# A change to a kernel

A Trainium2 kernel in Tile for eight cores. Each change is traced through the code before it is run; then its result is given, and at the end why.

## The inputs

From the reference program:

~~~python
kernel_name = 'mk_adaln_ffn_d1_seqx_r4_4d2ea3'
~~~

The reference program's inputs, by name, type and shape, before any split over the cores:

~~~text
x: bfloat16 [8, 256, 512]
cond_2048: bfloat16 [8, 512]
L0_cond_W_emb: bfloat16 [512, 1024]
L0_cond_b_emb: bfloat16 [1024]
L0_cond_g_norm: bfloat16 [512]
L0_cond_W_qkv: bfloat16 [512, 1536]
L0_cond_g_q: bfloat16 [32]
L0_cond_g_k: bfloat16 [32]
L0_cond_W_out: bfloat16 [512, 512]
L0_ffn_w1: bfloat16 [1408, 512]
L0_ffn_w2: bfloat16 [512, 1408]
L0_ffn_w3: bfloat16 [1408, 512]
~~~

## The kernel

This version passes the check below.

~~~python
from concourse import mybir
from concourse.kernels.custom_comms.operand import get_peer_info
from concourse.libnrt import ArmIdentity
BF16 = mybir.dt.bfloat16
F16 = mybir.dt.float16
F32 = mybir.dt.float32
ALU = mybir.AluOpType
ACT = mybir.ActivationFunctionType
AX = mybir.AxisListType
ENG = mybir.EngineType
CORES = ("core_a", "core_b", "hbm")
GROUPS = [list(range(8))]
MAGIC = 1536.0
NW = 1408 * 512
PIECES = [(0, slice(0, 512)), (1, slice(0, 256)), (1, slice(256, 512))]
def input_shard_spec():
    return {
        "x": (CORES, None, None),
        "cond_2048": (CORES, None),
        "L0_ffn_w1": (CORES, None),
        "L0_ffn_w2": (CORES, None),
        "L0_ffn_w3": (CORES, None),
    }
def kernel(tc, ins, outs):
    nc = tc.nc
    x_d, cond_d = ins["x"], ins["cond_2048"]
    wemb_d, bemb_d, gn_d = ins["L0_cond_W_emb"], ins["L0_cond_b_emb"], ins["L0_cond_g_norm"]
    wqkv_d, gq_d, gk_d, wout_d = ins["L0_cond_W_qkv"], ins["L0_cond_g_q"], ins["L0_cond_g_k"], ins["L0_cond_W_out"]
    w1_d, w2_d, w3_d = ins["L0_ffn_w1"], ins["L0_ffn_w2"], ins["L0_ffn_w3"]
    out = outs[0]
    logical_pa = {a.logical: a.pa for a in (ArmIdentity(k, n=128) for k in range(128))}
    with tc.sbuf_pool(name="c", bufs=1) as cp, \
            tc.sbuf_pool(name="wk", bufs=2) as wk, \
            tc.psum_pool(name="pq", bufs=2) as pq, \
            tc.psum_pool(name="ps", bufs=2) as ps, \
            tc.psum_pool(name="pt", bufs=2) as pt, \
            tc.manual_schedule(engines={ENG.PE, ENG.Activation, ENG.DVE}):
        cvec = cp.tile([4, 128], BF16, name="cvec")
        nc.scalar.dma_start(out=cvec[:], in_=cond_d[0].rearrange("(a b) -> a b", b=128))
        x_sb = cp.tile([128, 2, 512], BF16, name="x_sb")
        nc.sync.dma_start(out=x_sb[:], in_=x_d[0].rearrange("(t p) d -> p t d", p=128))
        gvec = cp.tile([12, 128], BF16, name="gvec")
        nc.scalar.dma_start(out=gvec[0:4, :], in_=gn_d[:].rearrange("(a b) -> a b", b=128))
        nc.scalar.dma_start(out=gvec[4:12, :], in_=bemb_d[:].rearrange("(a b) -> a b", b=128))
        wemb = cp.tile([128, 4, 1024], BF16, name="wemb")
        we_r = wemb_d[:, :].rearrange("(b p) c -> p b c", p=128)
        for i in range(2):
            nc.sync.dma_start(out=wemb[:, :, i * 512:(i + 1) * 512], in_=we_r[:, :, i * 512:(i + 1) * 512])
        wqkv = cp.tile([128, 4, 1536], BF16, name="wqkv")
        wq_r = wqkv_d[:, :].rearrange("(b p) c -> p b c", p=128)
        def load_qk(h):
            for c in range(2):
                cs = slice(c * 512 + h * 256, c * 512 + h * 256 + 256)
                nc.sync.dma_start(out=wqkv[:, :, cs], in_=wq_r[:, :, cs])
        load_qk(0)
        w13s = cp.tile([88, 2, 2, 512], BF16, name="w13s")
        w2s = cp.tile([64, 1408], BF16, name="w2s")
        nc.sync.dma_start(out=w13s[:, 0], in_=w1_d[:, :].rearrange("(i p) d -> p i d", p=88))
        nc.sync.dma_start(out=w13s[:, 1], in_=w3_d[:, :].rearrange("(i p) d -> p i d", p=88))
        nc.sync.dma_start(out=w2s[:], in_=w2_d[:, :])
        load_qk(1)
        nc.sync.dma_start(out=wqkv[:, :, 1024:1536], in_=wq_r[:, :, 1024:1536])
        wout = cp.tile([128, 4, 512], BF16, name="wout")
        nc.sync.dma_start(out=wout[:], in_=wout_d[:, :].rearrange("(b p) c -> p b c", p=128))
        warm = cp.tile([128, 512], BF16, name="warm")
        nc.vector.memset(warm[:], 0.0)
        onesb = cp.tile([128, 128], BF16, name="onesb")
        nc.vector.memset(onesb[:], 1.0)
        ident = cp.tile([128, 128], BF16, name="ident")
        nc.gpsimd.affine_select(out=ident[:], in_=onesb[:], pattern=[[-1, 128]], compare_op=ALU.is_equal,
                                fill=0.0, base=0, channel_multiplier=1)
        qvec = cp.tile([2, 4, 32], BF16, name="qvec")
        nc.gpsimd.dma_start(out=qvec[0:1], in_=gq_d[None, None, :].broadcast_to([1, 4, 32]))
        nc.gpsimd.dma_start(out=qvec[1:2], in_=gk_d[None, None, :].broadcast_to([1, 4, 32]))
        ones = cp.tile([128, 128], F32, name="ones")
        nc.vector.memset(ones[:], 1.0)
        eps6 = cp.tile([128, 1], F32, name="eps6")
        nc.vector.memset(eps6[:], 1e-6)
        magic = cp.tile([128, 1], F32, name="magic")
        nc.vector.memset(magic[:], MAGIC)
        nmagic = cp.tile([128, 1], F32, name="nmagic")
        nc.vector.memset(nmagic[:], -MAGIC)
        ident16 = cp.tile([128, 128], F16, name="ident16")
        nc.gpsimd.tensor_copy(out=ident16[:], in_=ident[:])
        ind = cp.tile([128, 28], BF16, name="ind")
        nc.vector.memset(ind[:], 0.0)
        e4 = cp.tile([128, 4], BF16, name="e4")
        nc.vector.memset(e4[:], 1.0 / 32)
        e5 = cp.tile([128, 4], BF16, name="e5")
        nc.gpsimd.affine_select(out=e5[:], in_=e4[:], pattern=[[-32, 4]], compare_op=ALU.is_ge,
                                fill=0.0, base=0, channel_multiplier=1)
        nc.gpsimd.affine_select(out=ind[:, 12:16], in_=e5[:], pattern=[[32, 4]], compare_op=ALU.is_ge,
                                fill=0.0, base=31, channel_multiplier=-1)
        ones_big = cp.tile([16, 512], F16, name="ones_big")
        nc.vector.memset(ones_big[:], 1.0)
        bc = cp.tile([16, 4, 4, 32], F16, name="bc")
        nc.gpsimd.affine_select(out=bc[:].rearrange("p a b c -> p (a b) c"),
                                in_=ones_big[:].rearrange("p (a c) -> p a c", c=32),
                                pattern=[[-1, 16], [0, 32]],
                                compare_op=ALU.is_equal, fill=0.0, base=0, channel_multiplier=1)
        sums = cp.tile([128, 4], F32, name="sums")
        nc.vector.memset(sums[:], 0.0)
        v_sb = cp.tile([128, 2, 16, 33], BF16, name="v_sb")
        nc.gpsimd.memset(v_sb[:, :, :, 32:33], 1.0)
        nc.scalar.preload_act_table_set("natural_log_exp_and_others")
        def keep_warm(n, pool=None, tag="s"):
            w_ps = (pool or ps).tile([128, 512], F32, name="w_ps", tag=tag)
            for _ in range(n):
                nc.tensor.matmul(w_ps[:], lhsT=warm[:, 0:128], rhs=warm[:], start=True, stop=True)
        keep_warm(8)
        ssq = cp.tile([128, 2], F32, name="ssq")
        xr = cp.tile([128, 2, 512], BF16, name="xr")
        xrs = cp.tile([128, 2], F32, name="xrs")
        xln = cp.tile([128, 2], F32, name="xln")
        for t in range(2):
            junk = wk.tile([128, 512], BF16, name="junk", tag="junk")
            nc.scalar.activation(out=junk[:], in_=x_sb[:, t, :], func=ACT.Square, accum_out=ssq[:, t:t + 1])
        nc.scalar.activation(out=xln[:], in_=ssq[:], func=ACT.Ln, scale=1.0 / 512, bias=eps6[:])
        nc.scalar.activation(out=xrs[:], in_=xln[:], func=ACT.Exp, scale=-0.5)
        c_ps = pt.tile([128, 4], BF16, name="c_ps", tag="t")
        nc.tensor.transpose(c_ps[:], cvec[:], ident[0:4, 0:4])
        keep_warm(4)
        cond_b = cp.tile([128, 4], BF16, name="cond_b")
        nc.vector.tensor_copy(out=cond_b[:], in_=c_ps[:])
        xTa_ps = pt.tile([128, 3, 2, 128], BF16, name="xTa_ps", tag="t")
        xTb_ps = pt.tile([128, 2, 128], BF16, name="xTb_ps", tag="t")
        xT_ps = [xTa_ps[:, 0], xTa_ps[:, 1], xTa_ps[:, 2], xTb_ps[:]]
        xnT = cp.tile([128, 4, 256], BF16, name="xnT")
        for t in range(2):
            nc.vector.tensor_scalar(out=xr[:, t, :], in0=x_sb[:, t, :], scalar1=xrs[:, t:t + 1], scalar2=None,
                                    op0=ALU.mult)
            for b in range(4):
                nc.tensor.transpose(xT_ps[b][:, t, :], xr[:, t, b * 128:(b + 1) * 128], ident[:])
        ss_ps = pq.tile([128, 8], F32, name="ss_ps", tag="q")
        for c in range(8):
            for b in range(4):
                nc.tensor.matmul(ss_ps[:, c:c + 1], lhsT=wemb[:, b, c * 128:(c + 1) * 128],
                                 rhs=cond_b[:, b:b + 1], start=b == 0, stop=b == 3)
        g_ps = pq.tile([128, 12], BF16, name="g_ps", tag="q")
        nc.tensor.transpose(g_ps[:], gvec[:], ident[0:12, 0:12])
        gb = cp.tile([128, 12], F32, name="gb")
        nc.vector.tensor_copy(out=gb[:], in_=g_ps[:])
        ss = cp.tile([128, 8], F32, name="ss")
        nc.vector.tensor_tensor(out=ss[:], in0=ss_ps[:], in1=gb[:, 4:12], op=ALU.add)
        a_sc = cp.tile([128, 4], F32, name="a_sc")
        nc.vector.scalar_tensor_tensor(out=a_sc[:], in0=ss[:, 0:4], scalar=1.0, in1=gb[:, 0:4],
                                       op0=ALU.add, op1=ALU.mult)
        keep_warm(5)
        for b in range(3):
            nc.vector.tensor_scalar(out=xnT[:, b, :], in0=xT_ps[b].rearrange("p t c -> p (t c)"),
                                    scalar1=a_sc[:, b:b + 1], scalar2=ss[:, 4 + b:5 + b],
                                    op0=ALU.mult, op1=ALU.add)
        nc.scalar.activation(out=xnT[:, 3, :], in_=xT_ps[3].rearrange("p t c -> p (t c)"), func=ACT.Identity,
                             scale=a_sc[:, 3:4], bias=ss[:, 7:8])
        def abs_sum(eng, src, col):
            p, n = src.shape
            if eng is nc.scalar:
                junk2 = wk.tile([128, 1024], BF16, name="junk2", tag="junk2")
                nc.scalar.activation(out=junk2[0:p, 0:n], in_=src, func=ACT.Abs, accum_out=sums[0:p, col:col + 1])
            else:
                nc.vector.tensor_reduce(out=sums[0:p, col:col + 1], in_=src, axis=AX.X, op=ALU.add,
                                        apply_absolute_value=True)
        qk_ps, qk_sb, qkn_sb, rms, rstds, pTs, sq_sb, bc_pss = {}, {}, {}, {}, {}, {}, {}, {}
        o_tok = cp.tile([128, 2, 512], BF16, name="o_tok")
        oT = cp.tile([128, 4, 256], BF16, name="oT")
        def proj(g, h):
            if h == 0:
                qk_ps[g] = pq.tile([128, 512], F32, name="qk_ps", tag="q")
            for b in range(4):
                nc.tensor.matmul(qk_ps[g][:, h * 256:(h + 1) * 256],
                                 lhsT=wqkv[:, b, h * 512 + g * 128:h * 512 + (g + 1) * 128],
                                 rhs=xnT[:, b, :], start=b == 0, stop=b == 3)
        def evac(g, eng):
            qk_sb[g] = cp.tile([128, 512], BF16, name=f"qk_sb{g}")
            if eng is nc.scalar:
                nc.scalar.copy(out=qk_sb[g][:], in_=qk_ps[g][:])
            else:
                nc.vector.tensor_copy(out=qk_sb[g][:], in_=qk_ps[g][:])
        def squares(g, eng):
            sq_sb[g] = wk.tile([128, 512], BF16, name="sq", tag="sq")
            eng.tensor_tensor(out=sq_sb[g][:], in0=qk_sb[g][:], in1=qk_sb[g][:], op=ALU.mult)
        def sumsq(g):
            gg = g % 2
            if gg == 0:
                rms[g // 2] = pt.tile([16, 256], F32, name="rms_ps", tag="t")
            for h in range(2):
                o = 12 - 4 * (2 * h + gg)
                nc.tensor.matmul(rms[g // 2][:], lhsT=ind[:, o:o + 16], rhs=sq_sb[g][:, h * 256:(h + 1) * 256],
                                 start=(gg == 0 and h == 0), stop=(gg == 1 and h == 1))
        def rstd_of(half):
            rln = wk.tile([16, 256], F32, name="rln", tag="rln")
            nc.scalar.activation(out=rln[:], in_=rms[half][:], func=ACT.Ln, bias=eps6[0:16, :])
            rstd = cp.tile([16, 256], F16, name=f"rstd{half}")
            nc.scalar.activation(out=rstd[:], in_=rln[:], func=ACT.Exp, scale=-0.5)
            rstds[half] = rstd
        def vproj(t):
            v_ps2 = pq.tile([128, 512], F32, name="v_ps2", tag="q")
            for b in range(4):
                nc.tensor.matmul(v_ps2[:], lhsT=xnT[:, b, t * 128:(t + 1) * 128], rhs=wqkv[:, b, 1024:1536],
                                 start=b == 0, stop=b == 3)
            nc.vector.tensor_copy(out=v_sb[:, t, :, 0:32], in_=v_ps2[:].rearrange("p (h d) -> p h d", d=32))
        def spread(g):
            bc_ps = pq.tile([128, 512], F32, name="bc_ps", tag="q")
            bc_pss[g] = bc_ps
            for h in range(2):
                nc.tensor.matmul(bc_ps[:, h * 256:(h + 1) * 256],
                                 lhsT=bc[:, 2 * h + g % 2].rearrange("p a b -> p (a b)"), rhs=rstds[g // 2][:],
                                 start=True, stop=True)
        def qknorm(g):
            bc_ps = bc_pss[g]
            qkn = cp.tile([128, 512], BF16, name=f"qkn{g}")
            qkn_sb[g] = qkn
            nc.vector.scalar_tensor_tensor(out=qkn[:, 0:256], in0=qk_sb[g][:, 0:256], scalar=gqk[:, 0:1],
                                           in1=bc_ps[:, 0:256], op0=ALU.mult, op1=ALU.mult)
            nc.vector.tensor_tensor(out=qkn[:, 256:512], in0=qk_sb[g][:, 256:512], in1=bc_ps[:, 256:512],
                                    op=ALU.mult)
        def scores(g, pr):
            qkn = qkn_sb[g]
            s_ps = ps.tile([128, 2, 512], F32, name="s_ps", tag="s")
            for kt in range(2):
                for i in range(2):
                    r = 32 * (2 * pr + i)
                    nc.tensor.matmul(s_ps[:, i, kt * 256:(kt + 1) * 256],
                                     lhsT=qkn[r:r + 32, 256 + kt * 128:256 + (kt + 1) * 128],
                                     rhs=qkn[r:r + 32, 0:256], start=True, stop=True)
            pT = wk.tile([128, 2, 512], BF16, name="pT", tag="pT", bufs=4)
            nc.scalar.activation(out=pT[:], in_=s_ps[:], func=ACT.Exp)
            pTs[g, pr] = pT
        o_pss = {}
        def pv(g, pr):
            if pr == 0:
                o_pss[g] = pt.tile([128, 2, 4, 33], F32, name="o_ps", tag="t")
            o_ps = o_pss[g]
            for j in (2 * pr, 2 * pr + 1):
                pT = pTs[g, j // 2]
                for t in range(2):
                    for kt in range(2):
                        nc.tensor.matmul(o_ps[:, t, j, :],
                                         lhsT=pT[:, j % 2, kt * 256 + t * 128:kt * 256 + (t + 1) * 128],
                                         rhs=v_sb[:, kt, 4 * g + j, :], start=kt == 0, stop=kt == 1)
        def normalise(g):
            o_ps = o_pss[g]
            rc = wk.tile([128, 2, 4, 1], F32, name="rc", tag="rc")
            nc.vector.reciprocal(out=rc[:], in_=o_ps[:, :, :, 32:33])
            for t in range(2):
                nc.vector.tensor_tensor(
                    out=o_tok[:, t, g * 128:(g + 1) * 128].rearrange("p (j d) -> p j d", d=32),
                    in0=o_ps[:, t, :, 0:32], in1=rc[:, t].broadcast_to([128, 4, 32]), op=ALU.mult)
        def flip(g):
            oT_ps = pt.tile([128, 256], BF16, name="oT_ps", tag="t")
            for t in range(2):
                nc.tensor.transpose(oT_ps[:, t * 128:(t + 1) * 128], o_tok[:, t, g * 128:(g + 1) * 128], ident[:])
            nc.vector.tensor_copy(out=oT[:, g, :], in_=oT_ps[:])
        pay13 = [cp.tile([128, 2, 4, 88], BF16, name=f"pay13{i}") for i in range(2)]
        pay2 = cp.tile([128, 11, 64], BF16, name="pay2")
        wall13 = [cp.tile([128, 8, 2, 4, 88], BF16, name=f"wall13{i}") for i in range(2)]
        wall2 = cp.tile([128, 8, 11, 64], BF16, name="wall2")
        mean = cp.tile([128, 4], F32, name="mean")
        nmean = cp.tile([128, 4], F32, name="nmean")
        rmean = cp.tile([128, 4], F32, name="rmean")
        mine = cp.tile([128, 4], F32, name="mine")
        every = cp.tile([128, 8, 4], F32, name="every")
        wqs = {}
        def send_sums():
            tot_ps = pt.tile([128, 4], F32, name="tot_ps", tag="t")
            nc.tensor.matmul(tot_ps[:], lhsT=ones[:], rhs=sums[:], start=True, stop=True)
            nc.vector.tensor_copy(out=mine[:, 0:3], in_=tot_ps[:, 0:3])
            nc.vector.tensor_tensor(out=mine[:, 3:4], in0=tot_ps[:, 3:4], in1=mine[:, 2:3], op=ALU.add)
            with tc.collective(replica_groups=GROUPS, shared_outs=[every[:]], sems=1) as cc:
                inc = cc.remote_dma_broadcast_einops(every[:], mine[:], remote_sem=cc.sems[0],
                                                     repeat="R p f -> S p R f")
                cc.wait_inc(cc.sems[0], inc, acquire=[every[:]])
        def means():
            nc.vector.tensor_reduce(out=mean[:], in_=every[:].rearrange("p r f -> p f r"), axis=AX.X, op=ALU.add)
            nc.vector.tensor_scalar(out=mean[:], in0=mean[:], scalar1=1.0 / NW, scalar2=1e-5, op0=ALU.mult,
                                    op1=ALU.max)
            nc.vector.tensor_scalar(out=nmean[:], in0=mean[:], scalar1=-1.0, scalar2=None, op0=ALU.mult)
            nc.vector.reciprocal(out=rmean[:], in_=mean[:])
        def wquant13(i):
            wcl = wk.tile([88, 2, 512], BF16, name="wcl", tag="wcl")
            wq = wk.tile([88, 2, 512], F16, name="wq", tag="wq")
            for w in range(2):
                nc.vector.tensor_scalar(out=wcl[:, w], in0=w13s[:, w, i], scalar1=mean[0:88, w:w + 1],
                                        scalar2=nmean[0:88, w:w + 1], op0=ALU.min, op1=ALU.max)
                nc.gpsimd.tensor_scalar(out=wq[:, w], in0=wcl[:, w], scalar1=rmean[0:88, w:w + 1],
                                        scalar2=MAGIC, op0=ALU.mult, op1=ALU.add)
            wqs[i] = wq
        def wflip13(i, eng):
            wt_ps = pt.tile([128, 2, 4, 88], F16, name="wt_ps", tag="t")
            for w in range(2):
                for b in range(4):
                    nc.tensor.transpose(wt_ps[:, w, b, :], wqs[i][:, w, b * 128:(b + 1) * 128], ident16[0:88, 0:88])
            dst, src = (z[:].rearrange("p w b c -> p (w b c)") for z in (pay13[i], wt_ps))
            if eng is nc.scalar:
                nc.scalar.activation(out=dst, in_=src, func=ACT.Identity, bias=nmagic[:])
            else:
                nc.vector.tensor_scalar(out=dst, in0=src, scalar1=MAGIC, scalar2=None, op0=ALU.subtract)
        def wquant2():
            wcl2 = cp.tile([64, 1408], BF16, name="wcl2")
            wq2 = cp.tile([64, 2, 8, 88], F16, name="wq2")
            nc.vector.tensor_scalar(out=wcl2[:], in0=w2s[:], scalar1=mean[0:64, 3:4], scalar2=nmean[0:64, 3:4],
                                    op0=ALU.min, op1=ALU.max)
            for i in range(2):
                nc.gpsimd.tensor_scalar(out=wq2[:, i], in0=wcl2[:].rearrange("p (r i c) -> p i r c", i=2, c=88)[:, i],
                                        scalar1=rmean[0:64, 3:4], scalar2=MAGIC, op0=ALU.mult, op1=ALU.add)
            wqs[2] = wq2
        def wflip2():
            wt_ps = pt.tile([128, 11, 64], F16, name="wt2_ps", tag="t")
            src = wqs[2][:].rearrange("p i r c -> p (i r c)")
            for j in range(11):
                nc.tensor.transpose(wt_ps[:, j, :], src[:, j * 128:(j + 1) * 128], ident16[0:64, 0:64])
            nc.scalar.activation(out=pay2[:].rearrange("p j c -> p (j c)"),
                                 in_=wt_ps[:].rearrange("p j c -> p (j c)"), func=ACT.Identity, bias=nmagic[:])
        def send_weights():
            with tc.collective(replica_groups=GROUPS, shared_outs=[w[:] for w in (*wall13, wall2)], sems=3) as cc:
                incs = []
                for k, (dst, src) in enumerate(zip((*wall13, wall2), (*pay13, pay2))):
                    d = dst[:].rearrange("p r j c -> p r (j c)") if k == 2 else dst[:].rearrange("p r w b c -> p r (w b c)")
                    s = src[:].rearrange("p j c -> p (j c)") if k == 2 else src[:].rearrange("p w b c -> p (w b c)")
                    incs.append(cc.remote_dma_broadcast_einops(d, s, remote_sem=cc.sems[k],
                                                               repeat="R p f -> S p R f"))
                for k, dst in enumerate((*wall13, wall2)):
                    cc.wait_inc(cc.sems[k], incs[k], acquire=[dst[:]])
        abs_sum(nc.scalar, w13s[:, 0].rearrange("p i d -> p (i d)"), 0)
        abs_sum(nc.vector, w13s[:, 1].rearrange("p i d -> p (i d)"), 1)
        proj(0, 0)
        proj(0, 1)
        evac(0, nc.scalar)
        squares(0, nc.vector)
        proj(1, 0)
        proj(1, 1)
        evac(1, nc.scalar)
        abs_sum(nc.vector, w2s[:, 0:704], 2)
        squares(1, nc.vector)
        abs_sum(nc.scalar, w2s[:, 704:1408], 3)
        sumsq(0)
        proj(2, 0)
        proj(2, 1)
        sumsq(1)
        rstd_of(0)
        evac(2, nc.vector)
        squares(2, nc.gpsimd)
        q_ps = pt.tile([128, 2], BF16, name="q_ps", tag="t")
        nc.tensor.transpose(q_ps[:], qvec[:].rearrange("p a b -> p (a b)"), ident[0:2, 0:2])
        gq_b = cp.tile([128, 2], F32, name="gq_b")
        nc.vector.tensor_copy(out=gq_b[:], in_=q_ps[:])
        gqk = cp.tile([128, 1], F32, name="gqk")
        nc.vector.scalar_tensor_tensor(out=gqk[:], in0=gq_b[:, 0:1], scalar=32 ** -0.5, in1=gq_b[:, 1:2],
                                       op0=ALU.mult, op1=ALU.mult)
        send_sums()
        proj(3, 0)
        proj(3, 1)
        evac(3, nc.scalar)
        squares(3, nc.gpsimd)
        spread(0)
        qknorm(0)
        spread(1)
        scores(0, 0)
        qknorm(1)
        scores(0, 1)
        sumsq(2)
        vproj(0)
        means()
        scores(1, 0)
        sumsq(3)
        rstd_of(1)
        vproj(1)
        wquant13(0)
        scores(1, 1)
        spread(2)
        qknorm(2)
        pv(0, 0)
        pv(0, 1)
        scores(2, 0)
        spread(3)
        qknorm(3)
        normalise(0)
        wflip13(0, nc.scalar)
        wquant13(1)
        scores(2, 1)
        flip(0)
        pv(1, 0)
        pv(1, 1)
        keep_warm(1, pq, "q")
        scores(3, 0)
        normalise(1)
        wflip13(1, nc.vector)
        keep_warm(1, pq, "q")
        scores(3, 1)
        wquant2()
        flip(1)
        pv(2, 0)
        pv(2, 1)
        keep_warm(2, pq, "q")
        normalise(2)
        flip(2)
        pv(3, 0)
        keep_warm(3, pq, "q")
        pv(3, 1)
        wflip2()
        send_weights()
        keep_warm(2, pq, "q")
        normalise(3)
        flip(3)
        fins = [cp.tile([128, cs.stop - cs.start], BF16, name=f"fin{k}") for k, (_, cs) in enumerate(PIECES)]
        st = [dict(), dict()]
        def outproj(t):
            tk = slice(t * 128, (t + 1) * 128)
            y_ps = pq.tile([128, 512], F32, name="y_ps", tag="q")
            for g in range(4):
                nc.tensor.matmul(y_ps[:], lhsT=oT[:, g, tk], rhs=wout[:, g, :], start=g == 0, stop=g == 3)
                if g == 0:
                    for g2 in range(3):
                        nc.tensor.matmul(y_ps[:, g2 * 128:(g2 + 1) * 128], lhsT=oT[:, g2, tk], rhs=ident[:],
                                         start=False, stop=False, skip_group_check=True)
                if g == 2:
                    nc.tensor.matmul(y_ps[:, 384:512], lhsT=oT[:, 3, tk], rhs=ident[:],
                                     start=False, stop=False, skip_group_check=True)
            st[t].update(y=y_ps)
        def yquant(t):
            y_ps = st[t]["y"]
            am = wk.tile([128, 1], F32, name="am", tag="am")
            nc.vector.tensor_reduce(out=am[:], in_=y_ps[:], axis=AX.X, op=ALU.max, apply_absolute_value=True)
            dq = wk.tile([128, 1], F32, name="dq", tag="dq")
            nc.vector.tensor_scalar(out=dq[:], in0=am[:], scalar1=1e-5, scalar2=1.0 / 127, op0=ALU.max, op1=ALU.mult)
            sc = wk.tile([128, 1], F32, name="sc", tag="sc")
            nc.vector.reciprocal(out=sc[:], in_=dq[:])
            yq = wk.tile([128, 512], F16, name="yq", tag="yq")
            nc.scalar.activation(out=yq[:], in_=y_ps[:], func=ACT.Identity, scale=sc[:], bias=magic[:])
            c13 = wk.tile([128, 2], F32, name="c13", tag="c13")
            nc.vector.tensor_scalar(out=c13[:], in0=mean[:, 0:2], scalar1=dq[:], scalar2=None, op0=ALU.mult)
            st[t].update(c13=c13, yq=yq)
        def yflip(t):
            yq = st[t]["yq"]
            yT_ps = pt.tile([128, 4, 128], F16, name="yT_ps", tag="t")
            for b in range(4):
                nc.tensor.transpose(yT_ps[:, b, :], yq[:, b * 128:(b + 1) * 128], ident16[:])
            xq = wk.tile([128, 4, 128], BF16, name="xq", tag="xq")
            nc.vector.tensor_scalar(out=xq[:], in0=yT_ps[:], scalar1=MAGIC, scalar2=127.0,
                                    op0=ALU.subtract, op1=ALU.min)
            hh = wk.tile([128, 1408], F32, name="hh", tag="hh")
            hm = wk.tile([128, 4], F32, name="hm", tag="hm")
            st[t].update(xq=xq, hh=hh, hm=hm)
        def up(t, c):
            s = st[t]
            c13, xq, hh, hm = s["c13"], s["xq"], s["hh"], s["hm"]
            rs = slice(4 * (c % 2), 4 * (c % 2) + 4)
            h_ps = ps.tile([128, 2, 512], F32, name="h_ps", tag="s")
            for w in range(2):
                for b in range(4):
                    nc.tensor.matmul(h_ps[:, w, 0:352].rearrange("p (r c) -> p r c", r=4), lhsT=xq[:, b, :],
                                     rhs=wall13[c // 2][:, rs, w, b, :], start=b == 0, stop=b == 3)
            sg = wk.tile([128, 352], F32, name="sg", tag="sg")
            nc.scalar.activation(out=sg[:], in_=h_ps[:, 0, 0:352], func=ACT.Silu, scale=c13[:, 0:1])
            cs = slice(c * 352, (c + 1) * 352)
            nc.vector.tensor_tensor(out=hh[:, cs], in0=h_ps[:, 1, 0:352], in1=sg[:], op=ALU.mult)
            nc.vector.tensor_reduce(out=hm[:, c:c + 1], in_=hh[:, cs], axis=AX.X, op=ALU.max,
                                    apply_absolute_value=True)
        def hquant(t, split):
            s = st[t]
            c13, hh, hm = s["c13"], s["hh"], s["hm"]
            ha = wk.tile([128, 1], F32, name="ha", tag="ha")
            nc.vector.tensor_reduce(out=ha[:], in_=hm[:], axis=AX.X, op=ALU.max)
            hs = wk.tile([128, 1], F32, name="hs", tag="hs")
            nc.vector.tensor_scalar(out=hs[:], in0=ha[:], scalar1=c13[:, 1:2], scalar2=1e-5, op0=ALU.mult, op1=ALU.max)
            hr = wk.tile([128, 1], F32, name="hr", tag="hr")
            nc.vector.reciprocal(out=hr[:], in_=hs[:])
            hf = wk.tile([128, 1], F32, name="hf", tag="hf")
            nc.vector.tensor_scalar(out=hf[:], in0=hr[:], scalar1=127.0, scalar2=c13[:, 1:2], op0=ALU.mult, op1=ALU.mult)
            hq = wk.tile([128, 1408], F16, name="hq", tag="hq")
            nc.scalar.activation(out=hq[:, split:1408], in_=hh[:, split:1408], func=ACT.Identity, scale=hf[:],
                                 bias=magic[:])
            if split:
                nc.vector.tensor_scalar(out=hq[:, 0:split], in0=hh[:, 0:split], scalar1=hf[:], scalar2=MAGIC,
                                        op0=ALU.mult, op1=ALU.add)
            ho = wk.tile([128, 1], F32, name="ho", tag="ho")
            nc.vector.tensor_scalar(out=ho[:], in0=hs[:], scalar1=1.0 / 127, scalar2=mean[:, 3:4],
                                    op0=ALU.mult, op1=ALU.mult)
            hT = wk.tile([128, 11, 128], BF16, name="hT", tag="hT")
            s.update(hq=hq, ho=ho, hT=hT)
        def hflip(t, lo, hi):
            hq, hT = st[t]["hq"], st[t]["hT"]
            hT_ps = pt.tile([128, 4, 128], F16, name="hT_ps", tag="t")
            for j in range(lo, hi):
                nc.tensor.transpose(hT_ps[:, j - lo, :], hq[:, j * 128:(j + 1) * 128], ident16[:])
            nc.vector.tensor_scalar(out=hT[:, lo:hi, :], in0=hT_ps[:, 0:hi - lo, :], scalar1=MAGIC,
                                    scalar2=127.0, op0=ALU.subtract, op1=ALU.min)
        def down(t, lo, hi, cs=slice(0, 512)):
            if lo == 0:
                st[t]["o2", cs.start] = pq.tile([128, 512], F32, name="o2_ps", tag="q")
            rs = slice(cs.start // 64, cs.stop // 64)
            for j in range(lo, hi):
                nc.tensor.matmul(st[t]["o2", cs.start][:, cs].rearrange("p (r c) -> p r c", c=64),
                                 lhsT=st[t]["hT"][:, j, :], rhs=wall2[:, rs, j, :], start=j == 0, stop=j == 10)
        def finish(k):
            t, cs = PIECES[k]
            nc.vector.scalar_tensor_tensor(out=fins[k][:], in0=st[t]["o2", cs.start][:, cs], scalar=st[t]["ho"][:],
                                           in1=x_sb[:, t, cs], op0=ALU.mult, op1=ALU.add)
        outproj(0)
        yquant(0)
        outproj(1)
        keep_warm(4)
        yflip(0)
        yquant(1)
        up(0, 0)
        yflip(1)
        up(0, 1)
        up(0, 2)
        up(0, 3)
        up(1, 0)
        hquant(0, 704)
        up(1, 1)
        up(1, 2)
        hflip(0, 0, 4)
        hflip(0, 4, 8)
        up(1, 3)
        hflip(0, 8, 11)
        down(0, 0, 11)
        hquant(1, 896)
        finish(0)
        hflip(1, 0, 4)
        hflip(1, 4, 8)
        down(1, 0, 4, PIECES[1][1])
        hflip(1, 8, 11)
        down(1, 4, 11, PIECES[1][1])
        finish(1)
        down(1, 0, 11, PIECES[2][1])
        finish(2)
        gats = [cp.tile([128, 8, cs.stop - cs.start], BF16, name=f"gat{k}") for k, (_, cs) in enumerate(PIECES)]
        with tc.collective(replica_groups=GROUPS, shared_outs=[g[:] for g in gats], sems=len(PIECES)) as cc:
            for arm in tc.SwitchCoreId([ENG.Pool, ENG.SP], n=128):
                rank = arm.logical % 8
                base = arm.logical - rank
                root = logical_pa[base]
                if rank == 0:
                    cc.wait_entry_barrier(synchronizes=[g[:] for g in gats])
                for k, (t, cs) in enumerate(PIECES):
                    if rank:
                        peer = get_peer_info(arm.pa, root)
                        cc.remote_dma(gats[k][:, rank, :], fins[k][:], remote_sem=cc.sems[k], pid=peer.peer_pid,
                                      routing_id=peer.peer_routing_id, dma_engine_mask=peer.peer_dma_mask)
                    else:
                        ot = out[:, t * 128:(t + 1) * 128, cs].rearrange("r p d -> p r d")
                        nc.sync.dma_start(out=ot[:, 0, :], in_=fins[k][:])
                        inc = sum(get_peer_info(logical_pa[base + r], root).peer_dma_mask.bit_count()
                                  for r in range(1, 8))
                        cc.wait_inc(cc.sems[k], inc, acquire=[gats[k][:]])
                        nc.sync.dma_start(out=ot[:, 1:8, :], in_=gats[k][:, 1:8, :])
~~~

## The check

Each version is built for the chip and then run in the instruction-level simulator with its race detector on. The run must end, and the outputs must be finite and agree with the reference within bounds. A version can fail by a data race, a semaphore race, a deadlock, NaN or inf, wrong values, a read of memory that it has not written, or a refusal by the build. The simulator fills memory that was never written with NaN and refuses most reads of bytes that still belong to an earlier tile. Tile gives a tile its slot at its first write; tiles of one tag take their slots in the order in which the code first writes them, while other ready work may be reordered; a deadlock over slots is found when the kernel is built. The race detector takes semaphore waits and drains, with what follows from them, as order. Queue order serves between TensorE's matmuls and transposes, except in the row-tile case below; on another engine it does not order a compute instruction's write after an earlier compute instruction's read, whatever the distance. It also counts as data races, when nothing orders them, two engines on one PSUM bank and 32-partition quadrant, reads included; two matmuls from different row tiles of one tiling mode into one bank and quadrant; and two Pool instructions in which different Q7 cores both read or both write the same 16 partitions, the cores being counted from each operand's start partition. A wait on an engine's compute instruction covers its earlier compute instructions. Most reads of SBUF or PSUM bytes last written under another tensor's name are refused, padding included.

## Change 1, to the kernel above

~~~diff
--- before.py
+++ after.py
@@ -1,3 +1,4 @@
+from contextlib import ExitStack
 from concourse import mybir
 from concourse.kernels.custom_comms.operand import get_peer_info
 from concourse.libnrt import ArmIdentity
@@ -12,7 +13,7 @@
 GROUPS = [list(range(8))]
 MAGIC = 1536.0
 NW = 1408 * 512
-PIECES = [(0, slice(0, 512)), (1, slice(0, 256)), (1, slice(256, 512))]
+PIECES = [(0, slice(0, 256)), (0, slice(256, 512)), (1, slice(0, 256)), (1, slice(256, 512))]
 def input_shard_spec():
     return {
         "x": (CORES, None, None),
@@ -29,7 +30,7 @@
     w1_d, w2_d, w3_d = ins["L0_ffn_w1"], ins["L0_ffn_w2"], ins["L0_ffn_w3"]
     out = outs[0]
     logical_pa = {a.logical: a.pa for a in (ArmIdentity(k, n=128) for k in range(128))}
-    with tc.sbuf_pool(name="c", bufs=1) as cp, \
+    with ExitStack() as stack, tc.sbuf_pool(name="c", bufs=1) as cp, \
             tc.sbuf_pool(name="wk", bufs=2) as wk, \
             tc.psum_pool(name="pq", bufs=2) as pq, \
             tc.psum_pool(name="ps", bufs=2) as ps, \
@@ -52,11 +53,11 @@
             for c in range(2):
                 cs = slice(c * 512 + h * 256, c * 512 + h * 256 + 256)
                 nc.sync.dma_start(out=wqkv[:, :, cs], in_=wq_r[:, :, cs])
-        load_qk(0)
         w13s = cp.tile([88, 2, 2, 512], BF16, name="w13s")
         w2s = cp.tile([64, 1408], BF16, name="w2s")
         nc.sync.dma_start(out=w13s[:, 0], in_=w1_d[:, :].rearrange("(i p) d -> p i d", p=88))
         nc.sync.dma_start(out=w13s[:, 1], in_=w3_d[:, :].rearrange("(i p) d -> p i d", p=88))
+        load_qk(0)
         nc.sync.dma_start(out=w2s[:], in_=w2_d[:, :])
         load_qk(1)
         nc.sync.dma_start(out=wqkv[:, :, 1024:1536], in_=wq_r[:, :, 1024:1536])
@@ -145,6 +146,8 @@
         a_sc = cp.tile([128, 4], F32, name="a_sc")
         nc.vector.scalar_tensor_tensor(out=a_sc[:], in0=ss[:, 0:4], scalar=1.0, in1=gb[:, 0:4],
                                        op0=ALU.add, op1=ALU.mult)
+        q_ps = pq.tile([128, 2], BF16, name="q_ps", tag="q")
+        nc.tensor.transpose(q_ps[:], qvec[:].rearrange("p a b -> p (a b)"), ident[0:2, 0:2])
         keep_warm(5)
         for b in range(3):
             nc.vector.tensor_scalar(out=xnT[:, b, :], in0=xT_ps[b].rearrange("p t c -> p (t c)"),
@@ -152,6 +155,11 @@
                                     op0=ALU.mult, op1=ALU.add)
         nc.scalar.activation(out=xnT[:, 3, :], in_=xT_ps[3].rearrange("p t c -> p (t c)"), func=ACT.Identity,
                              scale=a_sc[:, 3:4], bias=ss[:, 7:8])
+        gq_b = cp.tile([128, 2], F32, name="gq_b")
+        nc.vector.tensor_copy(out=gq_b[:], in_=q_ps[:])
+        gqk = cp.tile([128, 1], F32, name="gqk")
+        nc.vector.scalar_tensor_tensor(out=gqk[:], in0=gq_b[:, 0:1], scalar=32 ** -0.5, in1=gq_b[:, 1:2],
+                                       op0=ALU.mult, op1=ALU.mult)
         def abs_sum(eng, src, col):
             p, n = src.shape
             if eng is nc.scalar:
@@ -193,12 +201,14 @@
             rstd = cp.tile([16, 256], F16, name=f"rstd{half}")
             nc.scalar.activation(out=rstd[:], in_=rln[:], func=ACT.Exp, scale=-0.5)
             rstds[half] = rstd
+        v_pss = {}
         def vproj(t):
-            v_ps2 = pq.tile([128, 512], F32, name="v_ps2", tag="q")
+            v_pss[t] = pq.tile([128, 512], F32, name="v_ps2", tag="q")
             for b in range(4):
-                nc.tensor.matmul(v_ps2[:], lhsT=xnT[:, b, t * 128:(t + 1) * 128], rhs=wqkv[:, b, 1024:1536],
+                nc.tensor.matmul(v_pss[t][:], lhsT=xnT[:, b, t * 128:(t + 1) * 128], rhs=wqkv[:, b, 1024:1536],
                                  start=b == 0, stop=b == 3)
-            nc.vector.tensor_copy(out=v_sb[:, t, :, 0:32], in_=v_ps2[:].rearrange("p (h d) -> p h d", d=32))
+        def vevac(t):
+            nc.vector.tensor_copy(out=v_sb[:, t, :, 0:32], in_=v_pss[t][:].rearrange("p (h d) -> p h d", d=32))
         def spread(g):
             bc_ps = pq.tile([128, 512], F32, name="bc_ps", tag="q")
             bc_pss[g] = bc_ps
@@ -214,43 +224,38 @@
                                            in1=bc_ps[:, 0:256], op0=ALU.mult, op1=ALU.mult)
             nc.vector.tensor_tensor(out=qkn[:, 256:512], in0=qk_sb[g][:, 256:512], in1=bc_ps[:, 256:512],
                                     op=ALU.mult)
-        def scores(g, pr):
+        def scores(g, t):
             qkn = qkn_sb[g]
-            s_ps = ps.tile([128, 2, 512], F32, name="s_ps", tag="s")
+            s_ps = ps.tile([128, 2, 2, 2, 128], F32, name="s_ps", tag="s")
             for kt in range(2):
                 for i in range(2):
-                    r = 32 * (2 * pr + i)
-                    nc.tensor.matmul(s_ps[:, i, kt * 256:(kt + 1) * 256],
-                                     lhsT=qkn[r:r + 32, 256 + kt * 128:256 + (kt + 1) * 128],
-                                     rhs=qkn[r:r + 32, 0:256], start=True, stop=True)
-            pT = wk.tile([128, 2, 512], BF16, name="pT", tag="pT", bufs=4)
-            nc.scalar.activation(out=pT[:], in_=s_ps[:], func=ACT.Exp)
-            pTs[g, pr] = pT
-        o_pss = {}
-        def pv(g, pr):
-            if pr == 0:
-                o_pss[g] = pt.tile([128, 2, 4, 33], F32, name="o_ps", tag="t")
-            o_ps = o_pss[g]
-            for j in (2 * pr, 2 * pr + 1):
-                pT = pTs[g, j // 2]
-                for t in range(2):
-                    for kt in range(2):
-                        nc.tensor.matmul(o_ps[:, t, j, :],
-                                         lhsT=pT[:, j % 2, kt * 256 + t * 128:kt * 256 + (t + 1) * 128],
-                                         rhs=v_sb[:, kt, 4 * g + j, :], start=kt == 0, stop=kt == 1)
-        def normalise(g):
-            o_ps = o_pss[g]
-            rc = wk.tile([128, 2, 4, 1], F32, name="rc", tag="rc")
-            nc.vector.reciprocal(out=rc[:], in_=o_ps[:, :, :, 32:33])
-            for t in range(2):
-                nc.vector.tensor_tensor(
-                    out=o_tok[:, t, g * 128:(g + 1) * 128].rearrange("p (j d) -> p j d", d=32),
-                    in0=o_ps[:, t, :, 0:32], in1=rc[:, t].broadcast_to([128, 4, 32]), op=ALU.mult)
-        def flip(g):
-            oT_ps = pt.tile([128, 256], BF16, name="oT_ps", tag="t")
-            for t in range(2):
-                nc.tensor.transpose(oT_ps[:, t * 128:(t + 1) * 128], o_tok[:, t, g * 128:(g + 1) * 128], ident[:])
-            nc.vector.tensor_copy(out=oT[:, g, :], in_=oT_ps[:])
+                    for pr in range(2):
+                        r = 32 * (2 * pr + i)
+                        nc.tensor.matmul(s_ps[:, pr, i, kt, :], lhsT=qkn[r:r + 32, 256 + kt * 128:256 + (kt + 1) * 128],
+                                         rhs=qkn[r:r + 32, t * 128:(t + 1) * 128], start=True, stop=True)
+            pT = wk.tile([128, 4, 2, 128], BF16, name="pT", tag="pT", bufs=4)
+            nc.scalar.activation(out=pT[:].rearrange("p j k q -> p (j k q)"),
+                                 in_=s_ps[:].rearrange("p a b k q -> p (a b k q)"), func=ACT.Exp)
+            pTs[g, t] = pT
+        o_pss, oT_pss = {}, {}
+        def pv(g, t):
+            o_ps = o_pss[g, t] = pt.tile([128, 4, 33], F32, name="o_ps", tag="t")
+            for j in range(4):
+                for kt in range(2):
+                    nc.tensor.matmul(o_ps[:, j, :], lhsT=pTs[g, t][:, j, kt, :], rhs=v_sb[:, kt, 4 * g + j, :],
+                                     start=kt == 0, stop=kt == 1)
+        def normalise(g, t):
+            o_ps = o_pss[g, t]
+            rc = wk.tile([128, 4, 1], F32, name="rc", tag="rc")
+            nc.vector.reciprocal(out=rc[:], in_=o_ps[:, :, 32:33])
+            nc.vector.tensor_tensor(
+                out=o_tok[:, t, g * 128:(g + 1) * 128].rearrange("p (j d) -> p j d", d=32),
+                in0=o_ps[:, :, 0:32], in1=rc[:].broadcast_to([128, 4, 32]), op=ALU.mult)
+        def flip(t, gs):
+            oT_ps = pt.tile([128, 2, 128], BF16, name="oT_ps", tag="t")
+            for k, g in enumerate(gs):
+                nc.tensor.transpose(oT_ps[:, k, :], o_tok[:, t, g * 128:(g + 1) * 128], ident[:])
+            nc.vector.tensor_copy(out=oT[:, gs[0]:gs[-1] + 1, t * 128:(t + 1) * 128], in_=oT_ps[:, 0:len(gs), :])
         pay13 = [cp.tile([128, 2, 4, 88], BF16, name=f"pay13{i}") for i in range(2)]
         pay2 = cp.tile([128, 11, 64], BF16, name="pay2")
         wall13 = [cp.tile([128, 8, 2, 4, 88], BF16, name=f"wall13{i}") for i in range(2)]
@@ -282,7 +287,8 @@
             for w in range(2):
                 nc.vector.tensor_scalar(out=wcl[:, w], in0=w13s[:, w, i], scalar1=mean[0:88, w:w + 1],
                                         scalar2=nmean[0:88, w:w + 1], op0=ALU.min, op1=ALU.max)
-                nc.gpsimd.tensor_scalar(out=wq[:, w], in0=wcl[:, w], scalar1=rmean[0:88, w:w + 1],
+                eng = nc.vector if (i, w) == (0, 0) else nc.gpsimd
+                eng.tensor_scalar(out=wq[:, w], in0=wcl[:, w], scalar1=rmean[0:88, w:w + 1],
                                         scalar2=MAGIC, op0=ALU.mult, op1=ALU.add)
             wqs[i] = wq
         def wflip13(i, eng):
@@ -309,114 +315,30 @@
             src = wqs[2][:].rearrange("p i r c -> p (i r c)")
             for j in range(11):
                 nc.tensor.transpose(wt_ps[:, j, :], src[:, j * 128:(j + 1) * 128], ident16[0:64, 0:64])
-            nc.scalar.activation(out=pay2[:].rearrange("p j c -> p (j c)"),
-                                 in_=wt_ps[:].rearrange("p j c -> p (j c)"), func=ACT.Identity, bias=nmagic[:])
-        def send_weights():
-            with tc.collective(replica_groups=GROUPS, shared_outs=[w[:] for w in (*wall13, wall2)], sems=3) as cc:
-                incs = []
-                for k, (dst, src) in enumerate(zip((*wall13, wall2), (*pay13, pay2))):
-                    d = dst[:].rearrange("p r j c -> p r (j c)") if k == 2 else dst[:].rearrange("p r w b c -> p r (w b c)")
-                    s = src[:].rearrange("p j c -> p (j c)") if k == 2 else src[:].rearrange("p w b c -> p (w b c)")
-                    incs.append(cc.remote_dma_broadcast_einops(d, s, remote_sem=cc.sems[k],
-                                                               repeat="R p f -> S p R f"))
-                for k, dst in enumerate((*wall13, wall2)):
-                    cc.wait_inc(cc.sems[k], incs[k], acquire=[dst[:]])
-        abs_sum(nc.scalar, w13s[:, 0].rearrange("p i d -> p (i d)"), 0)
-        abs_sum(nc.vector, w13s[:, 1].rearrange("p i d -> p (i d)"), 1)
-        proj(0, 0)
-        proj(0, 1)
-        evac(0, nc.scalar)
-        squares(0, nc.vector)
-        proj(1, 0)
-        proj(1, 1)
-        evac(1, nc.scalar)
-        abs_sum(nc.vector, w2s[:, 0:704], 2)
-        squares(1, nc.vector)
-        abs_sum(nc.scalar, w2s[:, 704:1408], 3)
-        sumsq(0)
-        proj(2, 0)
-        proj(2, 1)
-        sumsq(1)
-        rstd_of(0)
-        evac(2, nc.vector)
-        squares(2, nc.gpsimd)
-        q_ps = pt.tile([128, 2], BF16, name="q_ps", tag="t")
-        nc.tensor.transpose(q_ps[:], qvec[:].rearrange("p a b -> p (a b)"), ident[0:2, 0:2])
-        gq_b = cp.tile([128, 2], F32, name="gq_b")
-        nc.vector.tensor_copy(out=gq_b[:], in_=q_ps[:])
-        gqk = cp.tile([128, 1], F32, name="gqk")
-        nc.vector.scalar_tensor_tensor(out=gqk[:], in0=gq_b[:, 0:1], scalar=32 ** -0.5, in1=gq_b[:, 1:2],
-                                       op0=ALU.mult, op1=ALU.mult)
-        send_sums()
-        proj(3, 0)
-        proj(3, 1)
-        evac(3, nc.scalar)
-        squares(3, nc.gpsimd)
-        spread(0)
-        qknorm(0)
-        spread(1)
-        scores(0, 0)
-        qknorm(1)
-        scores(0, 1)
-        sumsq(2)
-        vproj(0)
-        means()
-        scores(1, 0)
-        sumsq(3)
-        rstd_of(1)
-        vproj(1)
-        wquant13(0)
-        scores(1, 1)
-        spread(2)
-        qknorm(2)
-        pv(0, 0)
-        pv(0, 1)
-        scores(2, 0)
-        spread(3)
-        qknorm(3)
-        normalise(0)
-        wflip13(0, nc.scalar)
-        wquant13(1)
-        scores(2, 1)
-        flip(0)
-        pv(1, 0)
-        pv(1, 1)
-        keep_warm(1, pq, "q")
-        scores(3, 0)
-        normalise(1)
-        wflip13(1, nc.vector)
-        keep_warm(1, pq, "q")
-        scores(3, 1)
-        wquant2()
-        flip(1)
-        pv(2, 0)
-        pv(2, 1)
-        keep_warm(2, pq, "q")
-        normalise(2)
-        flip(2)
-        pv(3, 0)
-        keep_warm(3, pq, "q")
-        pv(3, 1)
-        wflip2()
-        send_weights()
-        keep_warm(2, pq, "q")
-        normalise(3)
-        flip(3)
+            nc.vector.tensor_scalar(out=pay2[:].rearrange("p j c -> p (j c)"),
+                                    in0=wt_ps[:].rearrange("p j c -> p (j c)"), scalar1=MAGIC, scalar2=None,
+                                    op0=ALU.subtract)
+        walls = (*wall13, wall2)
+        def send_weight(cc, k):
+            dst, src = walls[k], (*pay13, pay2)[k]
+            pat = "p r j c -> p r (j c)" if k == 2 else "p r w b c -> p r (w b c)"
+            inc = cc.remote_dma_broadcast_einops(dst[:].rearrange(pat), src[:].rearrange(pat.replace(" r", "")),
+                                                 remote_sem=cc.sems[k], repeat="R p f -> S p R f")
+            cc.wait_inc(cc.sems[k], inc, acquire=[dst[:]])
         fins = [cp.tile([128, cs.stop - cs.start], BF16, name=f"fin{k}") for k, (_, cs) in enumerate(PIECES)]
         st = [dict(), dict()]
-        def outproj(t):
+        def outproj(t, g):
             tk = slice(t * 128, (t + 1) * 128)
-            y_ps = pq.tile([128, 512], F32, name="y_ps", tag="q")
-            for g in range(4):
-                nc.tensor.matmul(y_ps[:], lhsT=oT[:, g, tk], rhs=wout[:, g, :], start=g == 0, stop=g == 3)
-                if g == 0:
-                    for g2 in range(3):
-                        nc.tensor.matmul(y_ps[:, g2 * 128:(g2 + 1) * 128], lhsT=oT[:, g2, tk], rhs=ident[:],
-                                         start=False, stop=False, skip_group_check=True)
-                if g == 2:
-                    nc.tensor.matmul(y_ps[:, 384:512], lhsT=oT[:, 3, tk], rhs=ident[:],
-                                     start=False, stop=False, skip_group_check=True)
-            st[t].update(y=y_ps)
+            if g == 0:
+                st[t]["y"] = pq.tile([128, 512], F32, name="y_ps", tag="q")
+            y_ps = st[t]["y"]
+            if g == 3:
+                nc.tensor.matmul(y_ps[:, 384:512], lhsT=oT[:, 3, tk], rhs=ident[:], start=False, stop=False,
+                                 skip_group_check=True)
+            nc.tensor.matmul(y_ps[:], lhsT=oT[:, g, tk], rhs=wout[:, g, :], start=g == 0, stop=g == 3)
+            if g < 3:
+                nc.tensor.matmul(y_ps[:, g * 128:(g + 1) * 128], lhsT=oT[:, g, tk], rhs=ident[:],
+                                 start=False, stop=False, skip_group_check=True)
         def yquant(t):
             y_ps = st[t]["y"]
             am = wk.tile([128, 1], F32, name="am", tag="am")
@@ -426,7 +348,11 @@
             sc = wk.tile([128, 1], F32, name="sc", tag="sc")
             nc.vector.reciprocal(out=sc[:], in_=dq[:])
             yq = wk.tile([128, 512], F16, name="yq", tag="yq")
-            nc.scalar.activation(out=yq[:], in_=y_ps[:], func=ACT.Identity, scale=sc[:], bias=magic[:])
+            if t == 0:
+                nc.vector.tensor_scalar(out=yq[:], in0=y_ps[:], scalar1=sc[:], scalar2=MAGIC, op0=ALU.mult,
+                                        op1=ALU.add)
+            else:
+                nc.scalar.activation(out=yq[:], in_=y_ps[:], func=ACT.Identity, scale=sc[:], bias=magic[:])
             c13 = wk.tile([128, 2], F32, name="c13", tag="c13")
             nc.vector.tensor_scalar(out=c13[:], in0=mean[:, 0:2], scalar1=dq[:], scalar2=None, op0=ALU.mult)
             st[t].update(c13=c13, yq=yq)
@@ -496,17 +422,104 @@
             t, cs = PIECES[k]
             nc.vector.scalar_tensor_tensor(out=fins[k][:], in0=st[t]["o2", cs.start][:, cs], scalar=st[t]["ho"][:],
                                            in1=x_sb[:, t, cs], op0=ALU.mult, op1=ALU.add)
-        outproj(0)
+        abs_sum(nc.scalar, w13s[:, 0].rearrange("p i d -> p (i d)"), 0)
+        abs_sum(nc.vector, w13s[:, 1].rearrange("p i d -> p (i d)"), 1)
+        proj(0, 0)
+        proj(0, 1)
+        evac(0, nc.scalar)
+        squares(0, nc.vector)
+        abs_sum(nc.scalar, w2s[:, 704:1408], 3)
+        proj(1, 0)
+        proj(1, 1)
+        evac(1, nc.scalar)
+        abs_sum(nc.vector, w2s[:, 0:704], 2)
+        squares(1, nc.vector)
+        sumsq(0)
+        proj(2, 0)
+        proj(2, 1)
+        send_sums()
+        sumsq(1)
+        rstd_of(0)
+        evac(2, nc.vector)
+        squares(2, nc.gpsimd)
+        proj(3, 0)
+        proj(3, 1)
+        evac(3, nc.scalar)
+        squares(3, nc.gpsimd)
+        spread(0)
+        qknorm(0)
+        scores(0, 0)
+        spread(1)
+        vproj(0)
+        qknorm(1)
+        cc = stack.enter_context(tc.collective(replica_groups=GROUPS, shared_outs=[w[:] for w in walls], sems=3))
+        means()
+        wquant13(0)
+        sumsq(2)
+        scores(1, 0)
+        vproj(1)
+        sumsq(3)
+        vevac(0)
+        rstd_of(1)
+        vevac(1)
+        scores(0, 1)
+        spread(2)
+        qknorm(2)
+        wflip13(0, nc.vector)
+        send_weight(cc, 0)
+        scores(2, 0)
+        spread(3)
+        qknorm(3)
+        pv(0, 0)
+        normalise(0, 0)
+        scores(3, 0)
+        wquant13(1)
+        pv(1, 0)
+        normalise(1, 0)
+        flip(0, (0, 1))
+        scores(1, 1)
+        pv(2, 0)
+        normalise(2, 0)
+        wflip13(1, nc.vector)
+        send_weight(cc, 1)
+        outproj(0, 0)
+        outproj(0, 1)
+        flip(0, (2,))
+        scores(2, 1)
+        outproj(0, 2)
+        pv(3, 0)
+        normalise(3, 0)
+        flip(0, (3,))
+        outproj(0, 3)
+        scores(3, 1)
+        nc.scalar.preload_act_table_set("silu_and_others")
         yquant(0)
-        outproj(1)
-        keep_warm(4)
+        wquant2()
+        pv(0, 1)
+        pv(1, 1)
+        keep_warm(2)
         yflip(0)
+        normalise(0, 1)
+        normalise(1, 1)
+        flip(1, (0, 1))
+        up(0, 0)
+        pv(2, 1)
+        normalise(2, 1)
+        pv(3, 1)
+        normalise(3, 1)
+        wflip2()
+        send_weight(cc, 2)
+        stack.close()
+        outproj(1, 0)
+        outproj(1, 1)
+        up(0, 1)
+        flip(1, (2, 3))
+        outproj(1, 2)
+        outproj(1, 3)
+        up(0, 2)
         yquant(1)
-        up(0, 0)
+        up(0, 3)
         yflip(1)
-        up(0, 1)
-        up(0, 2)
-        up(0, 3)
         up(1, 0)
         hquant(0, 704)
         up(1, 1)
@@ -515,17 +528,19 @@
         hflip(0, 4, 8)
         up(1, 3)
         hflip(0, 8, 11)
-        down(0, 0, 11)
+        down(0, 0, 11, PIECES[0][1])
         hquant(1, 896)
         finish(0)
+        down(0, 0, 11, PIECES[1][1])
         hflip(1, 0, 4)
         hflip(1, 4, 8)
-        down(1, 0, 4, PIECES[1][1])
+        finish(1)
+        down(1, 0, 4, PIECES[2][1])
         hflip(1, 8, 11)
-        down(1, 4, 11, PIECES[1][1])
-        finish(1)
-        down(1, 0, 11, PIECES[2][1])
+        down(1, 4, 11, PIECES[2][1])
         finish(2)
+        down(1, 0, 11, PIECES[3][1])
+        finish(3)
         gats = [cp.tile([128, 8, cs.stop - cs.start], BF16, name=f"gat{k}") for k, (_, cs) in enumerate(PIECES)]
         with tc.collective(replica_groups=GROUPS, shared_outs=[g[:] for g in gats], sems=len(PIECES)) as cc:
             for arm in tc.SwitchCoreId([ENG.Pool, ENG.SP], n=128):
~~~

### Trace

1. The hunks in order.
 - Imports and `PIECES`: `ExitStack`; four 256-column pieces.
 - The `with` line gains `stack`. `load_qk(0)` moves behind the `w13s` loads on the sync queue.
 - `q_ps`, `gq_b` and `gqk` move up; `q_ps` goes from pool `pt` tag "t" to `pq` tag "q".
 - `vproj` is split into `vproj` (PE) and `vevac` (DVE), through `v_pss`.
 - `scores(g, t)`: `s_ps` becomes `[128, 2, 2, 2, 128]`, indexed `pr, i, kt`; `pT` becomes `[128, 4, 2, 128]`.
 - `pv(g, t)`, `normalise(g, t)` and `flip(t, gs)`: one `o_ps` `[128, 4, 33]` per pair, tag "t".
 - `wquant13`: the (0, 0) rounding moves to DVE. `wflip2` evacuates on DVE.
 - `send_weight(cc, k)` replaces `send_weights`, inside a collective held open by `stack`.
 - `outproj(t, g)` goes one group at a time; `yquant(0)` rounds on DVE.
 - The call list is rewritten, with a preload of `silu_and_others`, and the tail has four pieces.

2. Pieces and tail. `down` for pieces 0 to 3 uses keys (t, 0) and (t, 256), each a new `o2_ps` when `lo == 0`. `rs` is 0:4 or 4:8, so 4 × 64 = 256 columns match `cs`. `finish(k)` for k = 0..3 follows its `down`. `gats` has four tiles of 8 × 256 BF16 and `sems=len(PIECES)` is 4. The indices agree.

3. Moved `q_ps`. Tag "q" sequence: `ss_ps`, `g_ps`, `q_ps`, `qk_ps` 0 to 3. Does `q_ps` get a slot? `ss_ps` is last read by the DVE add into `ss`, which precedes `keep_warm(5)` and waits on no later PE work. `gqk` is written before `qknorm(0)`. It closes.

4. Rest of tag "q": `bc0`, `bc1`, `v0`, `v1`, `bc2`, `bc3`, `y0`, `y1`, then the `o2` tiles. `bc1` needs `evac(3)`, which precedes the first Exp on ACT. `v0` needs `qknorm(0)` and `v1` needs `qknorm(1)`, both written on DVE before `means()`. `bc2` needs `vevac(0)`, which sits on DVE before `qknorm(2)`. `y0` needs `qknorm(2)` and `y1` needs `qknorm(3)`. The first `o2` needs `yquant(0)`, the second `yquant(1)`, the third `finish(0)`, the fourth `finish(1)`. Every release stands ahead of the instruction that needs it.

5. `scores`. Strides in fp32 elements are 512 for `pr`, 256 for `i` and 128 for `kt`. Index `pr` is therefore the 2 KiB bank. The row tile is `r = 32 * (2 * pr + i)`, with K = 32 and M = 128. First trips (kt = 0): i=0, pr=0 is rows 0–31 into bank 0; i=0, pr=1 is rows 64–95 into bank 1; i=1, pr=0 is rows 32–63 into bank 0. Bank 0 thus takes writes from row tiles 0 and 32 on the same four quadrants. The last trip (kt=1, i=1, pr=1) puts row 96 into bank 1, which row 64 also writes. In the old form the bank index was `i` with `pr` fixed, so one tile's bank had one row tile. Does anything order the two? Both are TensorE instructions with nothing between them but queue order. The Trainium skill's PSUM page says that different row tiles may not access one bank at the same time and that software must synchronise them. This is a data race if the build gets as far as a run.

6. `pT`, four slots. Order: (0,0), (1,0), (0,1), (2,0), (3,0), (1,1), (2,1), (3,1). (3,0) needs `pv(0, 0)` and (1,1) needs `pv(1, 0)`; both come before. For (2,1), `pv(2, 0)` has freed a slot. Even if the slot of (0,1) were demanded, PE reaches `pv(0, 1)` without needing the Exp of (2,1): `scores(3, 1)` needs only the Exp of (1,1) for its PSUM slot. No cycle here.

7. Tag "t", two slots, up to group 3. Order: `c_ps`, `xTa_ps`, `xTb_ps`, `rms0`, `tot_ps`, `rms1`, `wt0`, `o(0,0)`, `o(1,0)`, `oT`, `o(2,0)`, `wt1`, `oT`, `o(3,0)`, `oT`. `rms1` needs `rstd_of(0)`; `wt0` needs the `mine` copies; `o(0,0)` needs `rstd_of(1)`; `o(1,0)` needs `wflip13(0)` on DVE. The next `oT` needs `normalise(0, 0)`, `o(2,0)` needs `normalise(1, 0)`, `wt1` needs the first flip's copy. Then `oT` for group 2 needs `normalise(2, 0)`, `o(3,0)` needs `wflip13(1)`, and `oT` for group 3 needs the previous flip's copy. Each release stands earlier in the code.

8. Tag "t" next: the calls are `pv(0, 1)`, `pv(1, 1)`, `keep_warm(2)`, `yflip(0)`, `normalise(0, 1)`, `normalise(1, 1)`. `o(0,1)` takes the slot freed by `normalise(3, 0)`; `o(1,1)` takes the one freed by `flip(0, (3,))`. Both slots are now live. `yflip(0)` writes `yT_ps = pt.tile([128, 4, 128], F16, name="yT_ps", tag="t")`, a third tile. Who frees a slot? Only `normalise(0, 1)` and `normalise(1, 1)` read the `o` tiles, on DVE. Ahead of them on DVE stands the `xq` `tensor_scalar` of `yflip(0)`, which reads `yT_ps`.

9. Could DVE overtake? `tc.manual_schedule(engines={ENG.PE, ENG.Activation, ENG.DVE})` names both PE and DVE, which reads as code order on these engines. Then: transposes into `yT_ps` wait for the release of `o(0,1)`; that waits for `normalise(0, 1)`; that stands behind `xq`; `xq` waits for the transposes. It is a closed cycle on one core, independent of timing. The live tiles cannot share a slot. If DVE were reordered freely, `normalise(0, 1)` would be ready and the cycle would open; the `manual_schedule` argument speaks against that.

10. Remaining places. `outproj`: `start` at g = 0 clears the bank, the identity matmuls accumulate without start, and the g = 3 identity matmul stands before the `stop` matmul; the columns match. `oT` is flipped before each `outproj` group. `wquant13` on DVE writes F16 in SBUF, which is legal. `wflip2` on DVE reads F16 PSUM at aligned starts, also legal.

11. Collective. The sums' collective has exited before `stack.enter_context`. Each core sends semaphore k before waiting on k, and the k order is equal on all cores, so no cycle between cores is visible. `stack.close()` comes before the walls' last reads and after all three waits. `up(0, 0)` reads `wall13[0]`, acquired by the wait in `send_weight(cc, 0)`.

12. Weighing. Two faults stand: the slot cycle at `yflip(0)`, which is met when the kernel is built, and the row-tile bank race in `scores`, which is met only in a run. The first comes earlier and holds on every schedule that keeps code order on DVE. The forecast is a deadlock over the two "t" slots of `pt`; if the builder did let `normalise(0, 1)` pass, the data race would be next.

Verdict before the run: it deadlocks (chance of passing: 3 in 100).

### Result

The version deadlocked.

~~~text
concourse.bass_interp.DeadlockException: Deadlock detected!
Tile yT_ps_639 (needed by I-640, InstMatmult from kernel.py::363) is waiting for a slot of tag 't' of pool 'pt' (bufs=2); all of that tag's slots are held by o_ps_618, o_ps_627.
If the tiles on a line above must be live at the same time, raise bufs= for their tag or give some of them another tag.
Core 0, ins I-641, InstMatmult from kernel.py::363 deadlocked waiting for instruction I-640, InstMatmult from kernel.py::363 to start in instruction I-641
Core 0, ins I-642, InstMatmult from kernel.py::363 deadlocked waiting for instruction I-641, InstMatmult from kernel.py::363 to start in instruction I-642
Core 0, ins I-645, InstTensorScalarPtr from kernel.py::365 deadlocked waiting for instruction I-641, InstMatmult from kernel.py::363 to complete in instruction I-645
Core 0, ins I-645, InstTensorScalarPtr from kernel.py::365 deadlocked waiting for instruction I-643, InstMatmult from kernel.py::363 to complete in instruction I-645
Core 0, ins I-645, InstTensorScalarPtr from kernel.py::365 deadlocked waiting for instruction I-642, InstMatmult from /opt
~~~

## Trying a fix

Steps 8 and 9 found this: `yT_ps_639` lacks a tag "t" slot, `o_ps_618` and `o_ps_627` hold both, and I-645 is the `xq` instruction ahead of `normalise(0, 1)`. Both normalises must precede `yflip(0)`. Step 5's hidden bank race needs one row tile per bank, so `scores` is mended too.

~~~diff
--- before.py
+++ after.py
@@ -227,14 +227,15 @@
         def scores(g, t):
             qkn = qkn_sb[g]
-            s_ps = ps.tile([128, 2, 2, 2, 128], F32, name="s_ps", tag="s")
-            for kt in range(2):
-                for i in range(2):
-                    for pr in range(2):
+            pT = wk.tile([128, 4, 2, 128], BF16, name="pT", tag="pT", bufs=4)
+            for pr in range(2):
+                s_ps = ps.tile([128, 2, 512], F32, name="s_ps", tag="s")
+                for kt in range(2):
+                    for i in range(2):
                         r = 32 * (2 * pr + i)
-                        nc.tensor.matmul(s_ps[:, pr, i, kt, :], lhsT=qkn[r:r + 32, 256 + kt * 128:256 + (kt + 1) * 128],
+                        nc.tensor.matmul(s_ps[:, i, kt * 128:(kt + 1) * 128],
+                                         lhsT=qkn[r:r + 32, 256 + kt * 128:256 + (kt + 1) * 128],
                                          rhs=qkn[r:r + 32, t * 128:(t + 1) * 128], start=True, stop=True)
-            pT = wk.tile([128, 4, 2, 128], BF16, name="pT", tag="pT", bufs=4)
-            nc.scalar.activation(out=pT[:].rearrange("p j k q -> p (j k q)"),
-                                 in_=s_ps[:].rearrange("p a b k q -> p (a b k q)"), func=ACT.Exp)
+                nc.scalar.activation(out=pT[:, 2 * pr:2 * pr + 2].rearrange("p j k q -> p j (k q)"),
+                                     in_=s_ps[:, :, 0:256], func=ACT.Exp)
             pTs[g, t] = pT
         o_pss, oT_pss = {}, {}
@@ -499,7 +500,7 @@
         pv(1, 1)
         keep_warm(2)
-        yflip(0)
         normalise(0, 1)
         normalise(1, 1)
+        yflip(0)
         flip(1, (0, 1))
         up(0, 0)
~~~

Both `o` slots are now released ahead of `xq`, and the later "t" tiles find releases in code order. Each `scores` call takes two "s" tiles in turn; each Exp waits only for matmuls already issued, and the four `pT` slots still suffice. PSUM stays at eight banks. Reuse of a bank by another row tile waits for the Exp. The main risk left is an ordering fault around the long-open weights collective. Chance of passing: 77 in 100.

The patched version passed the check.

The run confirms that the build gets past the slot cycle and the whole passes, though not on a chip. It cures the fault. "Both normalises must precede" is false: one freed slot suffices, so moving `normalise(0, 1)` alone would have been enough. The `scores` hunk, never run alone, also removes the bank race step 5 predicted; it leaves half of each "s" bank unused and two `scores` calls can no longer have all their tiles live at once. No other printed place needs mending.

## Why change 1 failed

The rule that decides, that a tag's tiles share its `bufs` slots, is stated by the message. That DVE keeps code order is read from `tc.manual_schedule`, and the result agrees with it. Before the change `yflip(0)` stood behind `normalise(3)` and `flip(3)`, so no `o_ps` tile was live. In `scores`, a bank index `i` with `pr` fixed gave each bank of a tile one row tile.

On a chip. The build stops while the instructions are being ordered, so no program exists and nothing reaches a chip.

The trace in hindsight. The forecast was right. Step 9 hedged on reordering, a doubt the result settles.

Step 11's "after all three waits" is true only of the calls, and false if read as waits that have run. `cc.wait_inc` by default executes nothing and binds later accesses of the acquired buffers, so of the three counts only that of `wall13[0]` holds an access written before `stack.close()`, the reads in `up(0, 0)`. Step 4's "the first Exp on ACT" is true only of the Exps of `scores`: those into `xrs` and in `rstd_of(0)` stand before `evac(3)`, which does not change the step's conclusion.

Step 5's second fault was never shown by a run: the build stopped first, and the patched version mended it along with the cycle. Its indices are right: `s_ps[:, pr, i, kt, :]` puts row tiles 0 and 32 into bank 0, 64 and 96 into bank 1, where the PSUM page asks for synchronisation. In the patched version `s_ps[:, i, kt * 128:(kt + 1) * 128]` with one tile for each `pr` keeps one row tile per bank.

To carry over. When calls are reordered under a manual schedule, list each tag's tiles in code order and check that neither the instruction releasing a slot nor anything it waits for stands, on its own engine, behind an instruction that depends on the next tile to take that slot.
